# A change to a kernel

A Trainium2 kernel in raw Bass. Each change is traced through the code before it is run; then its result is given, and at the end why.

## The inputs

The reference program's inputs, by name, type and shape:

~~~text
x: float32 [8, 100, 512]
ctx_1024: float32 [8, 722, 512]
mask_BxS2_bk0: bool [8, 722]
g_xattn: float32 [2]
g_ffn: float32 [2]
L0_xattn_ln_x_g: float32 [512]
L0_xattn_ln_x_b: float32 [512]
L0_xattn_ln_l_g: float32 [512]
L0_xattn_ln_l_b: float32 [512]
L0_xattn_Wq: float32 [512, 1024]
L0_xattn_Wkv: float32 [512, 2048]
L0_xattn_Wout: float32 [1024, 512]
L0_xattn_ln_o_g: float32 [512]
L0_xattn_ln_o_b: float32 [512]
L0_ffn_router_w: float32 [512, 4]
L0_ffn_router_b: float32 [4]
L0_ffn_w1: float32 [4, 512, 2048]
L0_ffn_w3: float32 [4, 512, 2048]
L0_ffn_w2: float32 [4, 2048, 512]
L1_xattn_Wq: float32 [512, 512]
L1_xattn_bq: float32 [512]
L1_xattn_Wk: float32 [512, 512]
L1_xattn_bk: float32 [512]
L1_xattn_Wv: float32 [512, 512]
L1_xattn_bv: float32 [512]
L1_xattn_Wo: float32 [512, 512]
L1_xattn_bo: float32 [512]
L1_ffn_Wg: float32 [8, 512]
L1_ffn_W1: float32 [8, 1024, 512]
L1_ffn_W2: float32 [8, 1024, 512]
L1_ffn_W3: float32 [8, 512, 1024]
~~~

## The kernel

This version passes the check below. Parts that the changes do not touch are left out, as marked.

~~~python
import concourse.bass as bass
from concourse import mybir
from contextlib import ExitStack, contextmanager
F32 = mybir.dt.float32
F32R = mybir.dt.float32r
U8 = mybir.dt.uint8
ALU = mybir.AluOpType
ACT = mybir.ActivationFunctionType
AX = mybir.AxisListType
class Chain:
    def __init__(self, eng, sem):
        self.eng, self.sem, self.base, self.n = eng, sem, 1, 0
    def link(self, ins):
        self.n += 1
        ins.then_inc(self.sem, 1)
        self.eng.wait_ge(self.sem, self.base + self.n)
# ... lines 17 to 23 left out
        self.base, self.n = start + per * turns, 0
class RoutingAhead:
    def __init__(self, nc, name, ctx, x_shape, router_t, bias, logits):
        B, M, D = x_shape
        P = 128
        KD, E = D // P, router_t.shape[1]
        self.router_t, self.bias, self.experts = router_t, bias, E
        self.loads = 1 if bias is None else 2
        self.loaded, self.stored = (nc.alloc_semaphore(f"{name}_ahead_{n}") for n in ("loaded", "stored"))
        self.logits = logits[:, 0:B * E].rearrange("p (b e) -> p b e", e=E)
# ... lines 34 to 37 left out
    def load(self, eng):
        E = self.experts
        eng.dma_start(self.r_t[:, :, :], self.router_t.rearrange("(k p) e -> p k e", p=128), allow_slow_non_contiguous=True).then_inc(self.loaded, 16)
        if self.bias is not None:
            eng.dma_start(self.r_bias[:, :], self.bias.rearrange("(a e) -> a e", a=1).to_broadcast([128, E])).then_inc(self.loaded, 16)
def perceiver_attention(nc, ctx_rows, x_in, keep_mask, ln_x_g, ln_x_b, ln_l_g, ln_l_b, wq, wkv, wout,
                        ln_o_g, ln_o_b, gate, x_out, ahead):
    B, M, D = x_in.shape
    N = ctx_rows.shape[1]
    P = 128
# ... lines 48 to 64 left out
    BANK = 512
    PART = [(0, BANK), (BANK, KEYS - BANK)]
    NEED = [sum(1 for t in range(CT) if KCOLS[t] < c + n) for c, n in PART]
    HB = B // 2
# ... lines 69 to 73 left out
    HM = HB * M
    with ExitStack() as ctx:
        def sb(name, shape, dt=F32, where=ctx):
            return where.enter_context(nc.sbuf_tensor("a_" + name, shape, dt))
        def ps(name, shape):
            return ctx.enter_context(nc.psum_tensor("a_" + name, shape, F32))
        def sem(name):
            return nc.alloc_semaphore("a_" + name)
# ... lines 82 to 156 left out
        const_done = sem("const_done")
# ... lines 158 to 201 left out
        routed = sem("routed")
# ... lines 203 to 286 left out
        def _(sp):
# ... lines 288 to 291 left out
            def load_mask(b):
                sp.dma_start(mask_u8[0:M, :], keep_mask[b, :].rearrange("(a n) -> a n", a=1).to_broadcast([M, N])).then_inc(mask_loaded, 16)
            def load_latents(b):
                for dst, src in ((kvin_hi, lt_dram_hi), (kvin_lo, lt_dram_lo)):
                    for first, end, at in ((0, M, N),) if b % 2 == 0 else ((0, HD, KEYS - HD), (HD, M, N)):
                        sp.dma_start(dst[b % 2][:, :, at:at + end - first].bitcast(F32), src[b, :, :, first:end]).then_inc(lt_loaded, 16)
# ... lines 298 to 303 left out
            def store_queries(h):
                for dst, src in ((q_dram_hi, qs_hi), (q_dram_lo, qs_lo)):
                    sp.dma_start(dst[HB * h:HB * h + HB].rearrange("b p h m -> p b h m"), src[:, :, :, :].bitcast(F32)).then_inc(q_stored, 16)
# ... lines 307 to 309 left out
            for h in range(2):
                sp.dma_start(lat[0:M, HB * h:HB * h + HB, :], x_in[HB * h:HB * h + HB].rearrange("b p d -> p b d")).then_inc(l_loaded[h], 16)
# ... lines 312 to 315 left out
            for t, src in ((gain_x, ln_x_g), (bias_x, ln_x_b)):
                sp.dma_start(t[:, :], src.rearrange("(a n) -> a n", a=1).to_broadcast([P, D])).then_inc(x_gain_loaded, 16)
            for n in range(KD):
                load_weights(n)
            for t, src in ((gain_o, ln_o_g), (bias_o, ln_o_b)):
                sp.dma_start(t[:, :], src.rearrange("(a n) -> a n", a=1).to_broadcast([P, D])).then_inc(o_gain_loaded, 16)
            sp.dma_start(tanh_g[:, :], gate.to_broadcast([P, 1])).then_inc(o_gain_loaded, 16)
            ahead.load(sp)
            load_mask(0)
            sp.dma_start(res[0:M, :], x_in[0, :, :]).then_inc(res_loaded, 16)
# ... lines 326 to 348 left out
            for b in range(B):
# ... lines 350 to 361 left out
                if b:
                    sp.wait_ge(x_done, b)
                    sp.dma_start(x_out[b - 1, :, :], tail[0:M, :]).then_inc(x_stored, 16)
                    sp.dma_start(res[0:M, :], x_in[b, :, :]).then_inc(res_loaded, 16)
# ... lines 366 to 373 left out
            sp.dma_start(x_out[B - 1, :, :], tail[0:M, :]).then_inc(x_stored, 16)
# ... lines 375 to 378 left out
        def _(pool):
            pool.sem_inc(pool_chain, 1)
            own = Chain(pool, pool_chain)
            nc.gpsimd.memset(ident[:, :], 0.0).then_inc(const_done, 1)
            nc.gpsimd.memset(mean_var[:, :, :], 1.0).then_inc(const_done, 1)
            nc.gpsimd.memset(eps[:, :], EPS).then_inc(const_done, 1)
            nc.gpsimd.memset(probs[:, :, :], 0.0).then_inc(const_done, 1)
            nc.gpsimd.memset(mask_add[:, :], 0.0).then_inc(const_done, 1)
            pool.wait_ge(const_done, 1)
            nc.gpsimd.affine_select(out=ident[:, :], in_=ident[:, :], compare_op=ALU.not_equal, fill=1.0, base=0,
                                    pattern=[[-1, P]], channel_multiplier=1).then_inc(const_done, 1)
            def scale(p):
                for t in range(CT):
# ... lines 392 to 395 left out
                    nc.gpsimd.tensor_tensor(row, row, bias_x[0:n, :], ALU.add).then_inc(scaled_done, 1)
# ... lines 397 to 402 left out
            def add_bias(b):
                pool.wait_ge(res_loaded, 16 * (b + 1))
                nc.gpsimd.tensor_tensor(res[0:M, :], res[0:M, :], bias_o[0:M, :], ALU.add).then_inc(res_done, 1)
# ... lines 406 to 410 left out
        def _(act):
            act.wait_ge(const_done, 5)
# ... lines 413 to 455 left out
            def move_next(b):
                act.wait_ge(xt_ready, b + 1)
                if b:
                    act.wait_ge(routed, b)
# ... lines 460 to 531 left out
        def _(pe):
# ... lines 533 to 650 left out
            def route_next(b):
# ... lines 652 to 663 left out
                ins.then_inc(routed, 1)
# ... lines 665 to 673 left out
            pe.wait_ge(const_done, 6)
            for u in range(2 * KD):
                h, k = divmod(u, KD)
                pe.wait_ge(l_norm_done, HB * (h + 1))
# ... lines 678 to 743 left out
        def _(dve):
# ... lines 745 to 763 left out
            def normalise(tiles):
                for t in tiles:
                    n = CROWS[t]
                    nc.vector.tensor_scalar(rows[0:n, t, :], rows[0:n, t, :], mean_var[0:n, t, 0:1], rstd[0:n, t:t + 1],
                                            ALU.subtract, ALU.mult).then_inc(norm_done, 1)
# ... lines 769 to 774 left out
            def mask(i):
                dve.wait_ge(mask_loaded, 16 * (i + 1))
                nc.vector.tensor_scalar(mask_add[0:M, 0:N], mask_u8[0:M, :], 1.0, FAR, ALU.subtract, ALU.mult).then_inc(mask_done, 1)
                dve.wait_ge(mask_done, i + 1)
            def queries(u):
# ... lines 780 to 782 left out
                nc.vector.scalar_tensor_tensor(qs_lo[:, :, m, :], src, SCALE, qs_hi[:, :, m, :].bitcast(F32), ALU.mult, ALU.subtract).then_inc(q_lo_done, 1)
# ... lines 784 to 788 left out
            def maximum(n, x):
# ... lines 790 to 792 left out
                nc.vector.tensor_tensor_reduce(out=probs[0:M, x, 0:KEYS], in0=s_ps[0:M, x, 0:KEYS], in1=mask_add[0:M, :], scale=-1.0,
                                               scalar=3.0e38, op0=ALU.add, op1=ALU.min, accum_out=neg_max[0:M, x:x + 1]).then_inc(max_done, 1)
            def divide(n, x):
                dve.wait_ge(exp_done, 2 * n + x + 1)
                own.link(nc.vector.reciprocal(row_inv[0:M, x:x + 1], row_sum[0:M, x:x + 1]))
                nc.vector.tensor_scalar(probs[0:M, x, 0:KEYS], probs[0:M, x, 0:KEYS], row_inv[0:M, x:x + 1], None, ALU.mult).then_inc(p_done, 1)
# ... lines 799 to 823 left out
            def finish(i):
# ... lines 825 to 829 left out
                nc.vector.scalar_tensor_tensor(tail[0:M, :], tail[0:M, :], rstd[0:M, OUT:OUT + 1], res[0:M, :], ALU.mult, ALU.add).then_inc(x_done, 1)
# ... lines 831 to 836 left out
            def normalise_next(b):
                if b < B - 1:
                    dve.wait_ge(x_stored, 16 * b + 16)
                nc.vector.tensor_scalar(normal_of(b), tail[0:M, :], mean_var[0:M, NEXT_IN, 0:1], rstd[0:M, NEXT_IN:NEXT_IN + 1],
                                        ALU.subtract, ALU.mult).then_inc(xn_done, 1)
            def keep_logits(b):
                dve.wait_ge(routed, b + 1)
                if b == 0:
                    dve.wait_ge(ahead.loaded, 16 * ahead.loads)
                nc.vector.tensor_tensor(ahead.logits[0:M, b, :], route_bank(b)[0:M, 0:ahead.experts], ahead.r_bias[0:M, :], ALU.add).then_inc(route_sem(b), 1)
# ... lines 847 to 850 left out
            def low_latents(h):
                for k in range(KD):
                    dve.wait_ge(lt_hi_done, KD * h + k + 1)
                    at = (slice(0, P), k, slice(HM * h, HM * h + HM))
                    nc.vector.tensor_tensor(lt_lo[at], lat_t[at], lt_hi[at].bitcast(F32), ALU.subtract).then_inc(lt_lo_done, 1)
            for b in range(B):
                dve.wait_ge(l_loaded[b // HB], 16)
# ... lines 858 to 865 left out
            nc.vector.tensor_tensor(l_var[0:M, :], l_var[0:M, :], l_rstd[0:M, :], ALU.mult).then_inc(l_var_done, 1)
# ... lines 867 to 869 left out
            for b in range(B):
                nc.vector.tensor_scalar(lat[0:M, b, :], lat[0:M, b, :], l_mean_var[0:M, b, 0:1], l_rstd[0:M, b:b + 1],
                                        ALU.subtract, ALU.mult).then_inc(l_norm_done, 1)
            dve.wait_ge(const_done, 2)
# ... lines 874 to 895 left out
            for t in (gain_o, bias_o):
                nc.vector.tensor_scalar(t[:, :], t[:, :], tanh_g[:, 0:1], None, ALU.mult).then_inc(o_gain_done, 1)
            dve.wait_ge(const_done, 5)
            for i in range(B):
                for hp in range(PAIRS):
# ... lines 901 to 941 left out
                    for kind, *at in extras(i, hp):
                        if kind == "in":
                            prepare(*at)
# ... lines 945 to 963 left out
    nc.tensor.matmul(out, left_hi, right_lo, start=False, stop=False)
    return nc.tensor.matmul(out, left_lo, right_hi, start=False, stop=stop)
TOP = 2
def slots(tokens, experts):
    n = (TOP * tokens - experts) // 128 + experts
    return n + n % 2
# ... lines 970 to 975 stand in the diff
        KD, FG = D // P, HIDDEN // E
        def sb(n, shape, dt=F32, where=ctx):
            return where.enter_context(nc.sbuf_tensor(f"{name}_{n}", shape, dt))
        self.wab_hi = sb("wab_hi", [P, E, KD, 2 * FG], F32R)
        with ExitStack() as early:
            self.wab_raw = sb("wab_raw", [P, E, KD, 2 * FG], where=early)
# ... lines 982 to 984 left out
            self.at_row = sb("at_row", [P, B * TOP, P], F32R, where=front)
            self.in_slot = sb("in_slot", [P, B * TOP, 2, slots(tokens, E)], F32R, where=front)
        self.y_got = self.x_res = None
        if last:
            with ExitStack() as back:
                self.y_got = sb("y_got", [P, B, TOP, D], where=back)
# ... lines 991 to 997 stand in the diff
    PAD = B // 2
    KD = D // P
    E = routing.experts
    FG = HIDDEN // E
    FC = FG // P
    G = pieces.shape[0]
    PIECES = pieces.shape[1]
# ... lines 1005 to 1007 left out
    CORE, TAIL = core, SLOTS - core
    RING = 4
    BANK = 512
    DIRECT = min(core, LAST)
# ... lines 1012 to 1018 left out
    with ExitStack() as ctx:
        def sb(n, shape, dt=F32, where=ctx):
            return where.enter_context(nc.sbuf_tensor(f"{name}_{n}", shape, dt))
        def sem(n):
            return nc.alloc_semaphore(f"{name}_{n}")
        if tensors is None:
            tensors = ExpertTensors(nc, name, ctx, B, T, D, E, core, x_out is not None)
        wab_hi, wab_lo, x_hi, x_lo = tensors.wab_hi, tensors.wab_lo, tensors.x_hi, tensors.x_lo
        at_row, in_slot, y_got, x_res = tensors.at_row, tensors.in_slot, tensors.y_got, tensors.x_res
        logits = routing.logits
        wy_hi = sb("wy_hi", [P, E, FC, D], F32R)
        wy_lo = sb("wy_lo", [P, E, FC, D], F32R)
        y_acc = sb("y_acc", [P, CORE, D])
        raw = sb("raw", [P, RING, D])
        h_sb = sb("h_sb", [P, 2, FG])
        ident = sb("ident", [P, P])
        expert = sb("expert", [1, SLOTS + 1], U32)
# ... lines 1036 to 1042 stand in the diff
        free = [tensors.scratch[:, :]]
        def cut(*dims):
            n = 1
            for d in dims:
                n *= d
            piece, free[0] = free[0][:, 0:n], free[0][:, n:]
            if len(dims) == 2:
# ... lines 1050 to 1054 left out
        sums = [cut(PAD + B, E) for _ in range(4)]
        pos = cut(B, E)
        above, equal = (cut(B, E, E) for _ in range(2))
        before, starts_of = (cut(E, E) for _ in range(2))
        pos_f, offset = (cut(B, TOP) for _ in range(2))
        earlier = cut(P)
# ... lines 1061 to 1072 left out
        banks = ctx.enter_context(nc.psum_tensor(f"{name}_banks", [P, 8, BANK], F32))
# ... lines 1074 to 1079 left out
        y_scattered = sem("y_scattered") if handed is None else handed.scattered
# ... lines 1081 to 1083 left out
        const_done = sem("const_done")
# ... lines 1085 to 1156 left out
        def _(sp):
            for n in range(0, DIRECT, 2):
                sp.dma_start(y_acc[:, n:n + 2, :], pieces[0, n:n + 2, :, :].rearrange("c p d -> p c d")).then_inc(direct_loaded[n // 2], 16)
            def load(q, n):
                g, c = divmod(n, PIECES)
                if in_place(n):
                    if c == NEAR:
                        sp.wait_ge(h_ready[q], SIZE[q] * g)
                    if (c - NEAR) % PAIR == 0:
                        to = tensors.wab_raw[:, :, :, :].rearrange("p e k f -> p (e k f)")[:, BANK * c:BANK * (c + PAIR)].rearrange("p (c d) -> p c d", d=D)
                        sp.dma_start(to, pieces[g, c:c + PAIR, :, :].rearrange("c p d -> p c d")).then_inc(place_loaded[(c - NEAR) // PAIR][q], 16)
# ... lines 1168 to 1174 left out
                sp.dma_start(raw[:, slot % RING, :], pieces[g, c, :, :]).then_inc(raw_loaded[slot % RING][q], 16)
            sp.dma_start(tanh_g[:, :], gate.to_broadcast([P, 1])).then_inc(c_loaded, 16)
            def load_again():
                if x_out is not None:
                    sp.dma_start(x_res[0:M, :, :], x_in.rearrange("b p d -> p b d")).then_inc(x_again, 16)
# ... lines 1180 to 1225 left out
            for b in range(B):
                sp.wait_ge(x_done, b + 1)
                for at, first, end in ((0, 0, M - TURN), (M - TURN, M - TURN, M)) if b % 2 == 0 else ((TURN, 0, M - TURN), (0, M - TURN, M)):
                    sp.dma_start(x_out[b, at:at + end - first, :], x_res[first:end, b, :]).then_inc(x_stored, 16)
# ... lines 1230 to 1232 left out
        def _(pool):
            for q in range(2):
                pool.sem_inc(wlo_pool[q], LOW0)
            nc.gpsimd.memset(before, 1.0).then_inc(const_done, 1)
            nc.gpsimd.memset(earlier, 1.0).then_inc(const_done, 1)
            nc.gpsimd.memset(ones, 1.0).then_inc(const_done, 1)
            pool.wait_ge(const_done, 3)
            nc.gpsimd.affine_select(out=before, in_=before, compare_op=ALU.is_gt, fill=0.0, base=0,
                                    pattern=[[1, E], [-1, E]], channel_multiplier=0).then_inc(const_done, 1)
            nc.gpsimd.affine_select(out=earlier, in_=earlier, compare_op=ALU.is_gt, fill=0.0, base=0,
                                    pattern=[[1, P]], channel_multiplier=-1).then_inc(const_done, 1)
            for n in range(4):
                nc.gpsimd.memset(sums[n][:, 0:PAD, :], 0.0).then_inc(const_done, 1)
            nc.gpsimd.memset(table[:, :], 0.0).then_inc(const_done, 1)
            nc.gpsimd.memset(ident[:, :], 0.0).then_inc(const_done, 1)
            pool.wait_ge(const_done, 11)
            nc.gpsimd.affine_select(out=ident[:, :], in_=ident[:, :], compare_op=ALU.not_equal, fill=1.0, base=0,
                                    pattern=[[-1, P]], channel_multiplier=1).then_inc(const_done, 1)
# ... lines 1251 to 1257 left out
            def gather_rows(q):
                for s in range(SIZE[q]):
# ... lines 1260 to 1262 left out
                    nc.gpsimd.indirect_dma_start(y_acc[:, s, :], None, routing.xn_dram[:, :],
                                                 bass.IndirectOffsetOnAxis(ap=rows_at[:, 0, n:n + 1], axis=0)).then_inc(rows_loaded[n], 16)
# ... lines 1265 to 1284 left out
            if handed is not None:
                pool.sem_inc(handed.tail_done, 1)
        @block.scalar
        def _(act):
# ... lines 1289 to 1303 left out
            def group(q, g, turning):
                for s in range(SIZE[q]):
# ... lines 1306 to 1309 left out
                    nc.scalar.activation(h_sb[:, s % 2, :], banks[:, H + s % 2, 0:FG], ACT.Silu).then_inc(s_done[q], 1)
# ... lines 1311 to 1322 left out
            nc.scalar.activation(p_exp[0:M, :, :], p_exp[0:M, :, :], ACT.Exp).then_inc(exp_done, 1)
            act.wait_ge(c_loaded, 16)
            nc.scalar.activation(tanh_g[:, :], tanh_g[:, :], ACT.Tanh).then_inc(tanh_done, 1)
            act.wait_ge(const_done, 11)
# ... lines 1327 to 1346 left out
        def _(pe):
            pe.wait_ge(const_done, 5)
            nc.tensor.matmul(banks[:, CONST, 0:P], ones, earlier, start=True, stop=True)
            nc.tensor.matmul(banks[:, CONST, P:P + 1], earlier, ones[:, 0:1], start=True, stop=True).then_inc(iota_ready, 1)
            pe.wait_ge(chosen_done, 1)
            flat = "p b e -> p (b e)"
            nc.tensor.matmul(banks[:, POS, B * E:2 * B * E], ones[0:M, :], chosen[0:M, :, :].rearrange(flat), start=True, stop=True).then_inc(count_ready, 1)
            nc.tensor.matmul(banks[0:M, POS, 0:B * E], earlier[0:M, 0:M], chosen[0:M, :, :].rearrange(flat), start=True, stop=True).then_inc(count_ready, 1)
# ... lines 1355 to 1367 left out
            pe.wait_ge(const_done, 12)
# ... lines 1369 to 1394 left out
            def first_group(q, turning, experts):
                size = SIZE[q]
                with pe.Fori(0, 1):
# ... lines 1398 to 1400 left out
                    for s in range(size):
                        if turning:
                            pe.wait_ge(xlo_done[q], s + 1)
                        pe.wait_ge(wlo_dve[q], LOW0 + PER + PER * experts[s])
# ... lines 1405 to 1414 left out
            def other_groups(q, experts):
                size = SIZE[q]
                with pe.Fori(0, G - 2) as i:
                    g = i + 1
                    for s in range(size):
                        pe.wait_ge(wlo_pool[q], LOW0 + POOL_FIRST + PER + PIECES * i + PER * experts[s])
# ... lines 1421 to 1429 left out
                with pe.Fori(G - 2, G - 1) as i:
                    g = i + 1
                    for s in range(size):
                        pe.wait_ge(wlo_pool[q], LOW0 + POOL_FIRST + PER + PIECES * i + PER * experts[s])
                        hidden(q, g, s, experts[s])
# ... lines 1435 to 1439 left out
                        if s >= lead:
                            project(q, g, s - lead, experts[s - lead])
                    turn_hidden(q, g, size - 1)
                    for s in range(size - lead, size):
                        project(q, g, s, experts[s])
# ... lines 1445 to 1457 left out
        def _(dve):
            dve.sem_inc(chain, 1)
            for q in range(2):
                dve.sem_inc(h_done[q], H0)
                dve.sem_inc(lo_done[q], LO0)
                dve.sem_inc(add_done[q], ADD0)
# ... lines 1464 to 1477 stand in the diff
            dve.wait_ge(iota_ready, 1)
            own.link(nc.vector.tensor_copy(iota, banks[:, CONST, 0:P]))
            nc.vector.tensor_scalar(slot_at, iota[:, 0:SLOTS + 1], float(P), None, ALU.mult)
            nc.vector.tensor_scalar(row_at, iota, -float(P), None, ALU.add)
            own.link(nc.vector.tensor_copy(token, banks[:, CONST, P:P + 1]))
            nc.vector.tensor_scalar(unused_at, slot_at[:, 0:SLOTS], token[:, 0:1], float(1 + TOP * T), ALU.add, ALU.add)
            own.link(nc.vector.tensor_scalar(token_of[0:M, :], iota[0:M, 0:B], float(M), token[0:M, 0:1], ALU.mult, ALU.add))
            for k in range(TOP):
                ins = nc.vector.tensor_scalar(pair_of[0:M, :, k], token_of[0:M, :], float(TOP), float(k + 1), ALU.mult, ALU.add)
            own.link(ins)
            dve.wait_ge(const_done, 9)
            dve.wait_ge(count_ready, 2)
            each = slice(PAD, PAD + B)
            own.link(nc.vector.tensor_copy(sums[0][:, each, :], banks[:, POS, B * E:2 * B * E].rearrange("p (b e) -> p b e", e=E)))
            for n, d in enumerate((1, 2, 4)):
                own.link(nc.vector.tensor_tensor(sums[n + 1][:, each, :], sums[n][:, each, :], sums[n][:, PAD - d:PAD - d + B, :], ALU.add))
            total = sums[3][:, PAD + B - 1, :]
            own.link(nc.vector.tensor_tensor(filled, total.unsqueeze(2).to_broadcast([P, E, TILES]),
                                             slot_at[:, 0:TILES].unsqueeze(1).to_broadcast([P, E, TILES]), ALU.is_gt))
            own.link(nc.vector.tensor_reduce(count, filled, axis=AX.X, op=ALU.add))
            own.link(nc.vector.tensor_tensor(starts_of, before, count.unsqueeze(1).to_broadcast([P, E, E]), ALU.mult))
            own.link(nc.vector.tensor_reduce(start, starts_of, axis=AX.X, op=ALU.add))
            own.link(nc.vector.tensor_tensor(end, start, count, ALU.add))
            own.link(nc.vector.tensor_tensor(passed, iota[:, 0:SLOTS].unsqueeze(2).to_broadcast([P, SLOTS, E]), end.unsqueeze(1).to_broadcast([P, SLOTS, E]), ALU.is_ge))
            own.link(nc.vector.tensor_reduce(expert_f, passed, axis=AX.X, op=ALU.add))
            nc.vector.tensor_scalar(expert[:, 0:SLOTS], expert_f[0:1, :], float(E - 1), None, ALU.min).then_inc(expert_done, 1)
            own.link(nc.vector.tensor_tensor(pos[0:M, :, :], banks[0:M, POS, 0:B * E].rearrange("p (b e) -> p b e", e=E),
                                             sums[3][0:M, PAD - 1:PAD - 1 + B, :], ALU.add))
            own.link(nc.vector.scalar_tensor_tensor(pos[0:M, :, :], start[0:M, :].unsqueeze(1).to_broadcast([M, B, E]), float(P),
                                                    pos[0:M, :, :], ALU.mult, ALU.add))
            for k in range(TOP):
                own.link(nc.vector.scalar_tensor_tensor(work[0:M, :, :], rank[0:M, :, :], float(k), pos[0:M, :, :], ALU.is_equal, ALU.mult))
                own.link(nc.vector.tensor_reduce(pos_f[0:M, :, k], work[0:M, :, :], axis=AX.X, op=ALU.add))
# ... lines 1511 to 1523 left out
            for n in range(TOP):
                i = slice(B * n, B * n + B)
                nc.vector.tensor_tensor(at_row[0:M, i, :], row_at[0:M, :].unsqueeze(1).to_broadcast(ROWS),
                                        passing[:, i].unsqueeze(2).to_broadcast(ROWS), ALU.is_equal).then_inc(at_row_done, 1)
# ... lines 1528 to 1535 left out
            nc.vector.tensor_copy(rows_at[:, 0, :], banks[:, CONST, 0:SLOTS]).then_inc(rows_done, 1)
# ... lines 1537 to 1548 left out
            def add(q, g, s):
                n = SIZE[q] * g + s
                dve.wait_ge(y_ready[q], n + 1)
                if g == 0:
                    nc.vector.tensor_copy(y_acc[:, s, :], banks[:, Y + s % 4, :]).then_inc(add_done[q], 1)
                else:
                    dve.wait_ge(add_done[q], ADD0 + n - SIZE[q] + 1)
                    nc.vector.tensor_tensor(y_acc[:, s, :], y_acc[:, s, :], banks[:, Y + s % 4, :], ALU.add).then_inc(add_done[q], 1)
            def group(q, g, turning):
                size = SIZE[q]
                for s in range(size):
                    n = size * g + s
                    dve.wait_ge(s_done[q], n + 1)
                    nc.vector.tensor_tensor(h_sb[:, s % 2, :], h_sb[:, s % 2, :], banks[:, H + s % 2, FG:2 * FG], ALU.mult).then_inc(h_done[q], 1)
# ... lines 1563 to 1614 left out
class ContextAhead:
    def __init__(self, nc, ctx, over, tokens, ctx_pieces, wk_t, wv_t):
        self.ctx_pieces, self.wk_t, self.wv_t = ctx_pieces, wk_t, wv_t
        KD, P, self.width = ctx_pieces.shape[1:]
        W = wk_t.shape[2]
        PIECE = KD * self.width
        def sb(n, shape, dt=F32, where=ctx):
            return where.enter_context(nc.sbuf_tensor("ahead_" + n, shape, dt))
# ... lines 1623 to 1656 left out
    def load_part(self, eng, c, part):
        KD = self.ctx_pieces.shape[1]
# ... lines 1659 to 1665 left out
class SumsAhead:
    RING = 4
    def __init__(self, nc, ctx, x_in, y_pairs, core):
        B, M, D = x_in.shape
        P = 128
        self.core, self.x_in, self.y_pairs, self.M = core, x_in, y_pairs, M
        self.y_got = ctx.enter_context(nc.sbuf_tensor("sums_y_got", [P, self.RING, TOP, D], F32))
        self.x_mid = ctx.enter_context(nc.sbuf_tensor("sums_x_mid", [P, B, D], F32))
        self.y_more = ctx.enter_context(nc.sbuf_tensor("sums_y_more", [P, B - self.RING, TOP, D], F32))
# ... lines 1675 to 1679 left out
    def load_stream(self, eng):
        R = self.RING
        for h in range(2):
            for p in PARTS:
                eng.dma_start(self.x_mid[p, R * h:R * h + R, :], self.x_in[R * h:R * h + R, p, :].rearrange("b p d -> p b d")).then_inc(self.x_loaded[h], 16)
    def load_half(self, eng, h):
        M = self.M
        for b in range(self.RING * h, self.RING * h + self.RING):
# ... lines 1688 to 1694 stand in the diff
    HD = D // H
    KD = D // P
    QH = P // HD
    HH = H // 2
    T = B * M
    HT = T // 2
    HB = B // 2
    BJ = ahead.width // QH
    J = BJ // B
    BANK = 512
    RING = sums.RING
    EPS = 1e-5
    SCALE = HD ** -0.5
    with ExitStack() as ctx:
        def sb(n, shape, dt=F32, where=ctx):
            return where.enter_context(nc.sbuf_tensor("g_" + n, shape, dt))
        def sem(n):
            return nc.alloc_semaphore("g_" + n)
        with ExitStack() as early:
            first_lo = sb("first_lo", [P, RING, TOP, D], F32R, where=early)
        sb("sums", [P, (RING * TOP + B) * D])
        y_got, x_mid, sums_of, x_loaded, y_loaded = sums.y_got, sums.x_mid, sums.of, sums.x_loaded, sums.y_loaded
# ... lines 1717 to 1725 left out
        s_max = sb("s_max", [P, 2, 2, HH])
        s_sum = sb("s_sum", [P, 2, 2, HH])
        tanh_g = sb("tanh_g", [P, 1])
        eps = sb("eps", [P, 1])
        ident = sb("ident", [P, P])
        stats = sb("stats", [P, B, 6])
# ... lines 1732 to 1737 stand in the diff
        q_late = ahead.flat[2][:, 0:KD * HT].rearrange("p (k t) -> p k t", t=HT)
        q_t = [[*(ahead.rest_x[:, HT * k:HT * k + HT] for k in range(KD - 1)), ahead.rest_w[:, 0:HT]], [q_late[:, k, :] for k in range(KD)]]
        probs = ahead.flat[2][:, KD * T:KD * T + 2 * H * J].rearrange("p (u n) -> p u n", u=2)
        probs_t = [t[:, 0:H * M] for t in ahead.last]
        x_next = [t[:, KD * T:KD * T + HB * D].rearrange("p (b d) -> p b d", d=D) for t in ahead.flat[0:2]]
        room = [t[:, :, :].rearrange("p k n -> p (k n)") for t in (ahead.wk, ahead.wv)]
        fits = room[0].shape[1] // (KD * M)
        next_t = [room[b // fits][:, KD * M * (b % fits):KD * M * (b % fits + 1)].rearrange("p (k q) -> p k q", q=M) for b in range(B)]
        v_nat = y_got[:, :, :, :].rearrange("p u k d -> p (u k) d")
        banks = ctx.enter_context(nc.psum_tensor("g_banks", [P, 8, BANK], F32))
        S, VN, TP, O, Y = 0, 4, 4, 6, 7
# ... lines 1749 to 1752 left out
        const_done = sem("const_done")
# ... lines 1754 to 1784 left out
        out_ready = sem("out_ready")
        x_done = sem("x_done")
        x_stored = sem("x_stored")
        next_var = sem("next_var")
        next_std = sem("next_std")
        next_norm = sem("next_norm")
# ... lines 1791 to 1796 stand in the diff
        bank_use = {}
        for kind, n in (("k", 0), ("v", 0), *(("x", b) for b in range(HB)), ("k", 1), ("v", 1), *(("q", m) for m in range(KD)),
                        ("k", 2), ("v", 2), *(("x", b) for b in range(HB, B)), *(("q", m) for m in range(KD, 2 * KD)),
                        ("k", 3), ("v", 3)):
            bank_use[kind, n] = len(bank_use)
        BANK_USES = len(bank_use) // 4
        assert len(bank_use) % 4 == 0
        def fill_bank(*key):
            return banks[:, bank_use[key] % 4, :]
        def fill_free(*key):
            return bank_free[bank_use[key] % 4]
        def s_banks(n):
            return banks[0:M, S + 2 * (n % 2):S + 2 * (n % 2) + 2, :]
        block = ctx.enter_context(nc.Block())
        @block.sync
        def _(sp):
            sp.dma_start(bias[:, :, :], bias_qkv).then_inc(bias_loaded, 16)
            sp.wait_ge(sums.tail_done, 1)
            sp.wait_ge(sums.scattered, 16 * sums.core)
            sums.load_half(sp, 0)
            sp.dma_start(wq_raw[:, :, :], wq_t).then_inc(wq_loaded, 16)
            ahead.load_piece(sp, 1)
            sums.load_half(sp, 1)
# ... lines 1820 to 1822 left out
            sp.dma_start(wo_raw[:, :, :], wo_t).then_inc(wo_loaded, 16)
            sp.dma_start(tanh_g[:, :], gate.to_broadcast([P, 1])).then_inc(c_loaded, 16)
            sp.dma_start(bo_b[0:M, :], bo.rearrange("(a n) -> a n", a=1).to_broadcast([M, D])).then_inc(c_loaded, 16)
            routing.load(sp)
            def store_normal(group):
                for b in group:
                    sp.wait_ge(next_norm, b + 1)
                    sp.dma_start(routing.xn_dram[M * b:M * b + M, :], x_next[b // HB][0:M, b % HB, :]).then_inc(routing.stored, 16)
            for b in range(B):
                sp.wait_ge(x_done, b + 1)
                sp.dma_start(x_out[b, :, :], x_mid[0:M, b, :]).then_inc(x_stored, 16)
                if b == 5:
                    store_normal(GROUPS[0])
                if b == 6:
                    store_normal(GROUPS[1])
            store_normal(GROUPS[2])
            sp.wait_ge(x_stored, 16 * B)
            sp.wait_ge(routing.stored, 16 * B)
        @block.gpsimd
        def _(pool):
            nc.gpsimd.memset(ident[:, :], 0.0).then_inc(const_done, 1)
            nc.gpsimd.memset(eps[:, :], EPS).then_inc(const_done, 1)
            pool.wait_ge(const_done, 2)
# ... lines 1846 to 1851 stand in the diff
                nc.gpsimd.tensor_tensor(x_mid[0:M, b, :], x_mid[0:M, b, :], bo_b[0:M, :], ALU.add).then_inc(base_done, 1)
        @block.scalar
        def _(act):
            act.wait_ge(bias_loaded, 16)
            nc.scalar.activation(q_bias[:, :], bias[:, 0, :], ACT.Copy, scale=SCALE).then_inc(q_bias_done, 1)
            def move_keys(c):
                act.wait_ge(kv_ready, 2 * c + 1)
                for r in range(QH):
                    p = slice(HD * r, HD * r + HD)
# ... lines 1861 to 1866 left out
            def deviations(h):
                act.wait_ge(var_done, h + 1)
                b = slice(HB * h, HB * h + HB)
# ... lines 1870 to 1885 left out
            act.wait_ge(const_done, 2)
# ... lines 1887 to 1903 left out
            def element(b):
# ... lines 1905 to 1907 left out
                nc.scalar.activation(v_nat[0:J, b, :], banks[0:J, VN + b % 4, :], ACT.Copy).then_inc(vn_done, 1)
# ... lines 1909 to 1911 left out
            def move_t(n, r):
# ... lines 1913 to 1915 left out
                nc.scalar.activation(probs_t[n % 2][0:J, 4 * M * r:4 * M * r + 4 * M], banks[0:J, TP + r % 2, 0:4 * M], ACT.Copy).then_inc(t_done, 1)
# ... lines 1917 to 1920 left out
            def move_next(b):
                act.wait_ge(next_turned, b + 1)
                nc.scalar.activation(next_t[b], banks[:, b % 3, :].rearrange("p (k q) -> p k q", q=P)[:, :, 0:M], ACT.Copy).then_inc(next_moved, 1)
# ... lines 1924 to 1952 left out
        def _(pe):
# ... lines 1954 to 1988 left out
            pe.wait_ge(const_done, 3)
# ... lines 1990 to 2005 left out
            def scores(n):
                if n >= 2:
                    pe.wait_ge(sub_done, n - 1)
                for c in range(KD):
                    at = QH * J * (c % 2)
# ... lines 2011 to 2019 left out
            def attend(n):
# ... lines 2021 to 2023 left out
                for h in range(H):
                    p, c = HD * (h % QH), M * (h // QH)
                    ins = nc.tensor.matmul(banks[p:p + HD, O, c:c + M], v_nat[0:J, n, HD * h:HD * h + HD], probs_t[n % 2][0:J, M * h:M * h + M],
                                           start=True, stop=True)
                ins.then_inc(o_ready, 1)
            def project(n):
# ... lines 2030 to 2034 left out
                t = slice(M * n, M * n + M)
                for k in range(KD):
                    ins = three(nc, banks[0:M, Y, :], xn_hi[:, k, t], xn_lo[:, k, t], wo_hi[:, k, :], wo_lo[:, k, :], k == 0, k == KD - 1)
                ins.then_inc(out_ready, 1)
            def turn_next(b):
# ... lines 2040 to 2043 left out
                for k in range(KD):
                    ins = nc.tensor.transpose(banks[:, b % 3, P * k:P * k + M], x_next[b // HB][0:M, b % HB, P * k:P * k + P], ident[0:M, 0:M])
                ins.then_inc(next_turned, 1)
            def route_next(b):
                if b == 0:
                    pe.wait_ge(routing.loaded, 16 * routing.loads)
                pe.wait_ge(next_moved, b + 1)
                E = routing.experts
                for k in range(KD):
                    ins = nc.tensor.matmul(banks[0:M, ROUTED, E * b:E * b + E], next_t[b][:, k, :], routing.r_t[:, k, :], start=(k == 0), stop=(k == KD - 1))
                ins.then_inc(routed, 1)
# ... lines 2055 to 2060 stand in the diff
            for n in range(4):
                pe.wait_ge(bank_free[n], BANK_USES)
            for b in range(4):
                element(b)
            scores(0)
            for b in range(4, B):
                element(b)
# ... lines 2068 to 2086 left out
        def _(dve):
            dve.sem_inc(chain, 1)
            own = Chain(dve, chain)
            def combine(b):
# ... lines 2091 to 2093 left out
                for k in range(TOP):
                    own.link(nc.vector.scalar_tensor_tensor(x_mid[0:M, b, :], sums_of(b)[:, k, :], gates[0:M, b, k:k + 1], x_mid[0:M, b, :],
# ... lines 2096 to 2102 left out
            def normalise(h):
# ... lines 2104 to 2106 left out
                for b in range(b0, b0 + HB):
                    nc.vector.tensor_scalar(x_norm[h][0:M, b - b0, :], x_mid[0:M, b, :], mean_var[0:M, b, 0:1], rstd[0:M, b:b + 1],
                                            ALU.subtract, ALU.mult).then_inc(norm_done, 1)
# ... lines 2110 to 2122 left out
            for b in range(HB):
                low_query_weights(b)
                low_tokens(b)
            for b in range(HB, B):
# ... lines 2127 to 2131 left out
            for b in range(HB, B):
                low_tokens(b)
            def rows(t, n):
                return t[0:M, n % 2, :, :].unsqueeze(3).to_broadcast([M, 2, HH, J])
            def lower(n):
                s = s_banks(n)[:, :, 0:HH * J].rearrange("p r (h j) -> p r h j", j=J)
                dve.wait_ge(s_ready, n + 1)
                own.link(nc.vector.tensor_reduce(s_max[0:M, n % 2, :, :], s, axis=AX.X, op=ALU.max))
# ... lines 2140 to 2142 left out
            def divide(n):
# ... lines 2144 to 2146 left out
                own.link(nc.vector.tensor_reduce(total, p, axis=AX.X, op=ALU.add))
                own.link(nc.vector.reciprocal(total, total))
                nc.vector.tensor_tensor(p, p, rows(s_sum, n), ALU.mult).then_inc(p_done, 1)
            def finish(n):
                dve.wait_ge(out_ready, n + 1)
                dve.wait_ge(base_done, n + 1)
                nc.vector.scalar_tensor_tensor(x_mid[0:M, n, :], banks[0:M, Y, :], tanh_g[0:M, 0:1], x_mid[0:M, n, :],
                                               ALU.mult, ALU.add).then_inc(x_done, 1)
            def low_output(n):
                dve.wait_ge(ohi_done, n + 1)
# ... lines 2157 to 2162 stand in the diff
                ins = nc.vector.bn_aggr(mean_var[0:M, b, :], stats[0:M, b, :])
                if any(b == group[-1] for group in GROUPS):
                    ins.then_inc(next_var, 1)
            def next_normal(g):
                group = GROUPS[g]
                at = slice(group[0], group[-1] + 1)
                dve.wait_ge(next_std, g + 1)
                own.link(nc.vector.reciprocal(rstd[0:M, at], std[0:M, at]))
                for b in group:
                    nc.vector.tensor_scalar(x_next[b // HB][0:M, b % HB, :], x_mid[0:M, b, :], mean_var[0:M, b, 0:1], rstd[0:M, b:b + 1],
                                            ALU.subtract, ALU.mult).then_inc(next_norm, 1)
# ... lines 2174 to 2179 left out
                nc.vector.tensor_tensor(wo_lo[:, k, :], wo_raw[:, k, :], wo_hi[:, k, :].bitcast(F32), ALU.subtract).then_inc(wo_lo_done, 1)
            dve.wait_ge(tanh_done, 1)
            nc.vector.tensor_scalar(bo_b[0:M, :], bo_b[0:M, :], tanh_g[0:M, 0:1], None, ALU.mult).then_inc(bo_done, 1)
            for n in range(B):
                if n + 2 < B:
                    lower(n + 2)
# ... lines 2186 to 2191 stand in the diff
                if n:
                    next_moments(n - 1)
                if n == 7:
                    next_normal(1)
# ... lines 2196 to 2203 stand in the diff
                    g_wq_t, g_wk_t, g_wv_t, g_wo_t, g_bias, g_bo, g_ctx,
                    m_wg_t, f_pieces, m_pieces, out):
    B, M, D = x.shape
    P = 128
    x1, x3 = (nc.dram_tensor(f"x_after_{n}", x.shape, F32, kind="Internal").ap() for n in (1, 3))
    y1, y2 = (nc.dram_tensor(f"y_{n}", [1 + TOP * B * M + P * slots(B * M, w.shape[1]), D], F32, kind="Internal").ap()
              for n, w in enumerate((f_router_w, m_wg_t)))
    with ExitStack() as ctx:
        logits = ctx.enter_context(nc.sbuf_tensor("logits", [P, B * m_wg_t.shape[1]], F32))
# ... lines 2213 to 2218 stand in the diff
        least = -(-B * M * TOP // P)
        even = m_wg_t.shape[1] * -(-B * M * TOP // m_wg_t.shape[1] // P)
        with nc.cleanup_on_exit(), ExitStack() as held:
            with ExitStack() as early:
                tensors = ExpertTensors(nc, "f", early, B, B * M, D, f_router_b.shape[0], least + least % 2, False)
            ahead = ContextAhead(nc, held, (tensors.wab_hi, tensors.wab_lo, tensors.x_hi, tensors.x_lo), B * M, g_ctx, g_wk_t, g_wv_t)
# ... lines 2225 to 2234 stand in the diff
        "L0_ffn_router_w", "L0_ffn_router_b",
        "g_wq_t", "g_wk_t", "g_wv_t", "g_wo_t", "g_bias_qkv", "L1_xattn_bo", "g_ctx",
        "m_wg_t", "f_pieces", "m_pieces"]
def weight_pieces(np, w_a, w_b, w_y):
    E, D, F = w_a.shape
    P = 128
    KD, FG = D // P, HIDDEN // E
    G, FC = F // FG, FG // P
    ab = np.stack([np.asarray(w).reshape(E, KD, P, G, FG) for w in (w_a, w_b)], axis=4)
    ab = ab.transpose(3, 2, 0, 1, 4, 5).reshape(G, P, -1, D).transpose(0, 2, 1, 3)
    y = np.asarray(w_y).reshape(E, G, FC, P, D).transpose(1, 0, 2, 3, 4).reshape(G, E * FC, P, D)
    return np.ascontiguousarray(np.concatenate([ab, y], axis=1))
def context_pieces(np, rows, heads, together):
    B, N, D = rows.shape
    P = 128
    J, C = N // heads, heads // together
    a = rows[:, 0:J * heads, :].reshape(B, J, C, together, D // P, P)
    return np.ascontiguousarray(a.transpose(2, 4, 5, 3, 0, 1).reshape(C, D // P, P, together * B * J))
def kernel(**inputs):
# ... lines 2254 to 2259 left out
    inputs["f_pieces"] = weight_pieces(_np, inputs["L0_ffn_w1"], inputs["L0_ffn_w3"], inputs["L0_ffn_w2"])
    inputs["m_pieces"] = weight_pieces(_np, *(_np.swapaxes(_np.asarray(inputs["L1_ffn_" + w]), 1, 2) for w in ("W1", "W2", "W3")))
    for n in "qkvo":
        inputs[f"g_w{n}_t"] = _np.asarray(inputs["L1_xattn_W" + n]).T.reshape(4, 128, 512).transpose(1, 0, 2)
    inputs["g_bias_qkv"] = _np.stack([_np.asarray(inputs["L1_xattn_b" + n]).reshape(-1, 128).T for n in "qkv"], axis=1)
    inputs["m_wg_t"] = _np.asarray(inputs["L1_ffn_Wg"]).T
    inputs["g_ctx"] = context_pieces(_np, _np.asarray(inputs["ctx_1024"]), 16, 4)
    rolled = _np.array(inputs["x"])
    rolled[1::2] = _np.roll(rolled[1::2], -TURN, axis=1)
# ... lines 2269 to 2272 left out
        args.append(nc.dram_tensor(name, a.shape, _mybir.dt.from_np(a.dtype), kind="ExternalInput").ap())
# ... lines 2274 to 2277 left out
~~~

## The check

Each version is built for the chip and then run in the instruction-level simulator with its race detector on. The run must end, and the outputs must be finite and agree with the reference within bounds. A version can fail by a data race, a semaphore race, a deadlock, NaN or inf, wrong values, a read of memory that it has not written, or a refusal by the build. The simulator fills memory that was never written with NaN and refuses most reads of bytes that still belong to an earlier tile.

## Change 1, to the kernel above

~~~diff
--- before.py
+++ after.py
@@ -970,6 +970,15 @@
 HIDDEN = 1024
 TURN = 36
 PARTS = (slice(0, 96), slice(96, 100))
+def order_experts(nc, own, logits, above, equal, before, rank):
+    M, B, E = logits.shape
+    other = logits.unsqueeze(2).to_broadcast([M, B, E, E])
+    this = logits.unsqueeze(3).to_broadcast([M, B, E, E])
+    nc.vector.tensor_tensor(above, other, this, ALU.is_gt)
+    own.link(nc.vector.tensor_tensor(equal, other, this, ALU.is_equal))
+    own.link(nc.vector.tensor_tensor(equal, equal, before.unsqueeze(1).to_broadcast([M, B, E, E]), ALU.mult))
+    own.link(nc.vector.tensor_tensor(above, above, equal, ALU.add))
+    return nc.vector.tensor_reduce(rank, above, axis=AX.X, op=ALU.add)
 class ExpertTensors:
     def __init__(self, nc, name, ctx, B, tokens, D, E, core, last):
         P = 128
@@ -991,7 +1000,7 @@
                 self.x_res = sb("x_res", [P, B, D], where=back)
         self.x_hi = sb("x_hi", [P, core, KD, P], F32R)
         self.x_lo = sb("x_lo", [P, core, KD, P], F32R)
-def gated_experts(nc, name, x_in, routing, pieces, gate, gates, y_pairs, x_out, core, tensors=None, ahead=None, handed=None):
+def gated_experts(nc, name, x_in, routing, pieces, gate, gates, ranks, y_pairs, x_out, core, tensors=None, ahead=None, handed=None):
     B, M, D = x_in.shape
     P = 128
     T = B * M
@@ -1036,7 +1045,9 @@
         rows_at = sb("rows_at", [P, 2, SLOTS], U32)
         tanh_g = sb("tanh_g", [P, 1])
         table = sb("table", [1, 2])
-        p_exp, rank, work = (sb(n, [P, B, E]) for n in ("p_exp", "rank", "work"))
+        both_ranks = [ranks[:, B * E * n:B * E * n + B * E].rearrange("p (b e) -> p b e", e=E) for n in range(2 if x_out is None else 1)]
+        rank, p_exp = both_ranks if x_out is None else (both_ranks[0], sb("p_exp", [P, B, E]))
+        work = sb("work", [P, B, E])
         l_max, p_sum = (sb(n, [P, B]) for n in ("l_max", "p_sum"))
         ht_hi = sb("ht_hi", [P, CORE, FC, P], F32R)
         ht_lo = sb("ht_lo", [P, CORE, FC, P], F32R)
@@ -1464,14 +1475,9 @@
                 dve.sem_inc(wlo_dve[q], LOW0)
             own = Chain(dve, chain)
             dve.wait_ge(const_done, 4)
-            other = logits[0:M, :, :].unsqueeze(2).to_broadcast([M, B, E, E])
-            this = logits[0:M, :, :].unsqueeze(3).to_broadcast([M, B, E, E])
             picked = chosen[0:M, :, :]
-            nc.vector.tensor_tensor(above[0:M, :, :, :], other, this, ALU.is_gt)
-            own.link(nc.vector.tensor_tensor(equal[0:M, :, :, :], other, this, ALU.is_equal))
-            own.link(nc.vector.tensor_tensor(equal[0:M, :, :, :], equal[0:M, :, :, :], before[0:M, :, :].unsqueeze(1).to_broadcast([M, B, E, E]), ALU.mult))
-            own.link(nc.vector.tensor_tensor(above[0:M, :, :, :], above[0:M, :, :, :], equal[0:M, :, :, :], ALU.add))
-            own.link(nc.vector.tensor_reduce(rank[0:M, :, :], above[0:M, :, :, :], axis=AX.X, op=ALU.add))
+            if x_out is None:
+                own.link(order_experts(nc, own, logits[0:M, :, :], above[0:M, :, :, :], equal[0:M, :, :, :], before[0:M, :, :], rank[0:M, :, :]))
             nc.vector.tensor_scalar(picked, rank[0:M, :, :], TOP - 0.5, None, ALU.is_lt).then_inc(chosen_done, 1)
             own.link(nc.vector.tensor_reduce(l_max[0:M, :], logits[0:M, :, :], axis=AX.X, op=ALU.max))
             nc.vector.tensor_tensor(p_exp[0:M, :, :], logits[0:M, :, :], l_max[0:M, :].unsqueeze(2).to_broadcast([M, B, E]), ALU.subtract).then_inc(shift_done, 1)
@@ -1688,7 +1694,7 @@
             rows = self.y_pairs[1 + TOP * M * b:1 + TOP * M * (b + 1), :].rearrange("(m k) d -> m (k d)", k=TOP)
             for p in PARTS:
                 eng.dma_start(self.of(b).rearrange("p k d -> p (k d)")[p, :], rows[p, :]).then_inc(self.y_loaded[b], 16)
-def strided_attention(nc, x_in, y_pairs, gates, ahead, sums, wq_t, bias_qkv, wo_t, bo, gate, x_out, routing):
+def strided_attention(nc, x_in, y_pairs, gates, ranks, ahead, sums, wq_t, bias_qkv, wo_t, bo, gate, x_out, routing):
     B, M, D = x_in.shape
     P = 128
     H = 16
@@ -1732,6 +1738,10 @@
         mean_var = sb("mean_var", [P, B, 2])
         std = sb("std", [P, B])
         rstd = sb("rstd", [P, B])
+        E = routing.experts
+        before = sb("before", [P, E, E])
+        above, equal = (sb(n, [P, HB, E, E]) for n in ("above", "equal"))
+        rank = ranks[:, 0:B * E].rearrange("p (b e) -> p b e", e=E)
         xn_hi, xn_lo = ahead.xn_hi, ahead.xn_lo
         x_norm = [y_got[:, :, 0, :], ahead.flat[0][:, KD * T:KD * T + HB * D].rearrange("p (b d) -> p b d", d=D)]
         first_lo = first_lo[:, :, 1, 0:HT]
@@ -1791,6 +1801,7 @@
         next_turned = sem("next_turned")
         next_moved = sem("next_moved")
         routed = sem("routed")
+        logits_moved = sem("logits_moved")
         chain = sem("chain")
         ROUTED = 3
         GROUPS = ((0, 1, 2, 3), (4, 5), (6, 7))
@@ -1846,6 +1857,10 @@
             nc.gpsimd.affine_select(out=ident[:, :], in_=ident[:, :], compare_op=ALU.not_equal, fill=1.0, base=0,
                                     pattern=[[-1, P]], channel_multiplier=1).then_inc(const_done, 1)
             nc.gpsimd.memset(k_bd[:, :, :, :], 0.0).then_inc(zero_k, 1)
+            nc.gpsimd.memset(before[:, :, :], 1.0).then_inc(const_done, 1)
+            pool.wait_ge(const_done, 4)
+            nc.gpsimd.affine_select(out=before[:, :, :], in_=before[:, :, :], compare_op=ALU.is_gt, fill=0.0, base=0,
+                                    pattern=[[1, E], [-1, E]], channel_multiplier=0).then_inc(const_done, 1)
             pool.wait_ge(bo_done, 1)
             for b in range(B):
                 pool.wait_ge(norm_done, b + 1)
@@ -2055,6 +2070,8 @@
             def route_group(g):
                 for n, b in enumerate(GROUPS[g]):
                     turn_next(b)
+                    if n == 1 and g:
+                        pe.wait_ge(logits_moved, g)
                     if n:
                         route_next(b - 1)
                 route_next(GROUPS[g][-1])
@@ -2157,6 +2174,14 @@
                 t = slice(M * n, M * n + M)
                 nc.vector.tensor_tensor(xn_lo[:, :, t], banks[:, O, 0:KD * M].rearrange("p (k q) -> p k q", q=M), xn_hi[:, :, t].bitcast(F32),
                                         ALU.subtract).then_inc(olo_done, 1)
+            def order(g):
+                group = GROUPS[g]
+                at = slice(group[0], group[-1] + 1)
+                dve.wait_ge(routed, group[-1] + 1)
+                dve.wait_ge(const_done, 5)
+                nc.vector.tensor_copy(routing.logits[0:M, at, :], banks[0:M, ROUTED, E * group[0]:E * (group[-1] + 1)].rearrange("p (b e) -> p b e", e=E)).then_inc(logits_moved, 1)
+                dve.wait_ge(logits_moved, g + 1)
+                own.link(order_experts(nc, own, routing.logits[0:M, at, :], above[0:M, 0:len(group), :, :], equal[0:M, 0:len(group), :, :], before[0:M, :, :], rank[0:M, at, :]))
             def next_moments(b):
                 dve.wait_ge(x_done, b + 1)
                 own.link(nc.vector.bn_stats(stats[0:M, b, :], x_mid[0:M, b, :]))
@@ -2186,6 +2211,8 @@
                     divide(n + 2)
                 if n == 6:
                     next_normal(0)
+                if n == 7:
+                    order(0)
                 if n:
                     finish(n - 1)
                 low_output(n)
@@ -2196,8 +2223,8 @@
             finish(B - 1)
             next_moments(B - 1)
             next_normal(2)
-            dve.wait_ge(routed, B)
-            nc.vector.tensor_copy(routing.logits[0:M, :, :], banks[0:M, ROUTED, 0:B * routing.experts].rearrange("p (b e) -> p b e", e=routing.experts))
+            order(1)
+            order(2)
 def flamingo_layers(nc, x, ctx_1024, mask_BxS2_bk0, g_xattn, g_ffn,
                     a_ln_x_g, a_ln_x_b, a_ln_l_g, a_ln_l_b, a_wq, a_wkv, a_wout, a_ln_o_g, a_ln_o_b,
                     f_router_w, f_router_b,
@@ -2213,6 +2240,7 @@
         route1 = RoutingAhead(nc, "f", ctx, x.shape, f_router_w, f_router_b, logits)
         route2 = RoutingAhead(nc, "m", ctx, x.shape, m_wg_t, None, logits)
         gates = ctx.enter_context(nc.sbuf_tensor("gates", [P, B, TOP], F32))
+        ranks = ctx.enter_context(nc.sbuf_tensor("ranks", [P, B * m_wg_t.shape[1]], F32))
         with nc.cleanup_on_exit():
             perceiver_attention(nc, ctx_1024, x, mask_BxS2_bk0, a_ln_x_g, a_ln_x_b, a_ln_l_g, a_ln_l_b, a_wq, a_wkv, a_wout,
                                 a_ln_o_g, a_ln_o_b, g_xattn[0:1], x1, route1)
@@ -2225,10 +2253,10 @@
             with ExitStack() as early:
                 sums = SumsAhead(nc, early, x1, y1, least + least % 2)
             with nc.cleanup_on_exit():
-                gated_experts(nc, "f", x1, route1, f_pieces, g_ffn[0:1], gates, y1, None, least + least % 2, tensors, ahead, sums)
-            strided_attention(nc, x1, y1, gates, ahead, sums, g_wq_t, g_bias, g_wo_t, g_bo, g_xattn[1:2], x3, route2)
+                gated_experts(nc, "f", x1, route1, f_pieces, g_ffn[0:1], gates, ranks, y1, None, least + least % 2, tensors, ahead, sums)
+            strided_attention(nc, x1, y1, gates, ranks, ahead, sums, g_wq_t, g_bias, g_wo_t, g_bo, g_xattn[1:2], x3, route2)
         with nc.cleanup_on_exit():
-            gated_experts(nc, "m", x3, route2, m_pieces, g_ffn[1:2], gates, y2, out, even)
+            gated_experts(nc, "m", x3, route2, m_pieces, g_ffn[1:2], gates, ranks, y2, out, even)
 _INS = ["x_rolled", "ctx_1024", "mask_BxS2_bk0", "g_xattn", "g_ffn",
         "L0_xattn_ln_x_g", "L0_xattn_ln_x_b", "L0_xattn_ln_l_g", "L0_xattn_ln_l_b", "L0_xattn_Wq", "L0_xattn_Wkv",
         "L0_xattn_Wout", "L0_xattn_ln_o_g", "L0_xattn_ln_o_b",
~~~

### Trace

1. Hunks in order.
 - `order_experts` is added: the five DVE ops of the old inline code, with three links inside and the reduce returned.
 - `gated_experts` takes `ranks`. `rank` (and `p_exp` when `x_out is None`) become views of it; `work` and the second call's `p_exp` stay local.
 - Its DVE body orders experts only when `x_out is None`.
 - `strided_attention` gets `before`, `above`, `equal`, a `rank` view and semaphore `logits_moved`.
 - Pool adds a memset and an affine_select of `before`, taking `const_done` to 5.
 - PE `route_group` waits on `logits_moved`.
 - DVE gets `order(g)`: `order(0)` at n == 7, `order(1)` and `order(2)` at the end, replacing the single copy of bank ROUTED.
 - `ranks` is allocated outside and passed to all three calls.

2. Helper against the old code. Old: `above` unlinked, then links on `equal`, `equal`, `above`, and on the `rank` reduce. New: three links inside and `own.link(order_experts(...))` outside, so four in the same sequence. `above` is written unlinked, but the following `equal` op on the same FIFO engine carries the awaited increment, and the later add comes after that wait. Operands are [M, n, E, E] views, and the shape comes from `logits[0:M, ...]`, so M, B, E unpack from three dims. In `order(1)` n is 2, and `above[0:M, 0:2, :, :]` matches. Equivalent.

3. Do the two halves of `ranks` fit in the "f" call? The width is B * E_m. The views need 2 * B * E_f. `banks[:, H + s % 2, FG:2 * FG]` inside a 512 bank needs FG <= 256, so E_f >= 4. The input list gives the expert counts: 4 (`L0_ffn_router_w`) and 8 (`L1_ffn_Wg`). With 4 and 8 the halves are columns 0:32 and 32:64 of 64. `logits[:, 0:B * E]` of a buffer sized by E_m already points to E_f being the smaller. Nothing printed contradicts the fit.

4. Does the "m" call read a written `rank`? It uses `ranks[:, 0:B * E]`, rows 0:M, E = E_m. `strided_attention` writes the identical view `ranks[:, 0:B * E]` with E = `routing.experts`, over groups 0:4, 4:6, 6:8, so all eight b are covered. The last reduce is linked, and DVE reads it later on the same engine. `before` is still made and awaited in "m" (`const_done` 4), because `starts_of` needs it. `chosen_done` still follows the read of `rank`.

5. Old users of `ranks` before `order(0)`: in "f", `p_exp` is written by DVE and by ACT's Exp, which increments `exp_done`; the DVE wait on it is in left-out lines. The printed rank readers are DVE ops, early in that stage. Overwriting happens on DVE near the end of the next stage, and each of those reads has a linked or incremented successor. No printed reader remains.

6. `const_done` in `strided_attention`. Memsets of `ident` and `eps` give 2, the affine_select 3, the `before` memset 4, wait 4, then affine 5. Can PE's wait at 3 be met by the `before` memset instead of the first affine? Both are Pool instructions on a strict FIFO queue, with `k_bd`'s memset between them, so the third increment belongs to the affine. The second affine reads `before` only after wait 4. DVE reads `before` after wait 5, the total.

7. Bank 3 traffic. `turn_next` uses b % 3, banks 0 to 2; `v_nat` uses 4 to 7. Bank 3 is written by odd scores and by routing. `scores(7)` is consumed by `lower(7)`, issued at DVE n = 5, before `next_normal(0)` at n = 6, whose output the first `turn_next` transposes.
 - g = 0: route 0 to 3, `routed` = 4; `order(0)` waits 4, copies columns 0:4E, `logits_moved` = 1.
 - g = 1: turn 4, turn 5, PE waits 1, then route 4 and 5, `routed` = 6; `order(1)` copies, giving 2.
 - g = 2: turn 6, turn 7, PE waits 2, route 6 and 7, `routed` = 8; `order(2)` copies, giving 3.
 Every PE write to the bank is separated from the DVE read in both directions. Each group has at least two members, so `n == 1` always occurs. The Trainium skill's PSUM page says start clears bits and not data, so copied or still unread columns keep their values; within a group the b chains run one after another.

8. Can the waits form a cycle? `order(1)` is issued after `next_normal(2)`, so PE's wait for 2 does not hold back the `next_norm` values that `turn_next(6)` and `turn_next(7)` need. PE's wait for 1 depends on `order(0)`, issued before `next_normal(1)` at the end of n = 7.
 `order(0)` itself blocks DVE at n = 7 until `routed` is 4, ahead of `finish(6)` and `low_output(7)`. It is satisfiable if PE runs `route_group(0)` before the projection that needs `low_output(7)` (n = 7), and ACT runs `move_next(0..3)` without waiting on later DVE work. `next_normal(0)` is already issued at n = 6, and `divide(7)` at n = 5, so the inputs exist. The PE main loop (2068 to 2086) and the ACT loop (1924 to 1952) are left out; the point stays open, with the printed lines showing no cycle. SP's store of group 0 after `x_done` 6 agrees with an early first group.

9. Reuse inside `order`. `above` and `equal` hold HB = 4 groups, enough for GROUPS[0]. Group 1 overwrites `above` after group 0's linked reduce. `logits` columns are read after `dve.wait_ge(logits_moved, g + 1)`, each value reached only by DVE's own ordered increments.

10. Space and aliasing. "f" with E = 4 gains 256 bytes and drops 128 + 128. "m" gains 256 and drops its 256-byte `rank`. The strided stage gains 256 + 256 + 1024 + 1024 = 2560 bytes; its total cannot be formed. Does Pool's early memset of `before` land on `y_more` or on `y_acc`? The sums block fills 32 KiB, and `ident`, allocated ahead of `before` on the same stack, is memset at the very start without a wait. Those regions are contiguous, so memory beyond `ident` lies past them too. The outer 256-byte shift moves the overlay `g_sums` and `sums_y_got` alike.

11. Legality: bank 3 is copied by `tensor_copy` in fp32 to SBUF with one PSUM input, and Pool touches only SBUF. Both are allowed.

12. Weighing. No certain fault appears. The riskiest new access is DVE's read of bank 3 between routing groups, closed by `pe.wait_ge(logits_moved, g)` and `dve.wait_ge(routed, group[-1] + 1)`. The residual risks are a deadlock at `order(0)` through the unprinted PE order, then SBUF space in the strided stage. The forecast is a pass.

Verdict before the run: it passes the check (chance of passing: 77 in 100).

### Result

The version passed the check. It also gave the right result on a Trainium2 chip.

## Why change 1 passed

A near version failed with a data race:

~~~text
PsumBankConflict: PSUM bank conflict (core 0): PE WRITE(g_banks) and the earlier DVE READ(g_banks) both use PSUM bank 3, partitions 0-31, and nothing orders them: the earlier instruction is DVE instruction #1746 and engine PE is only synchronized with DVE instructions through #1745.
Prior Instruction I-21244 : DVE TensorCopy wait:S[g_const_done]>=5 out=[dt.float32@logits_set:[[64, 100], [1, 32]]] in=[dt.float32@g_banks_set+1536:[[4096, 100], [1, 32]]]  update:S[g_chain]++1
[cut]
~~~

From that version to this one:

~~~diff
--- before.py
+++ after.py
@@ -1802,4 +1802,5 @@
         next_moved = sem("next_moved")
         routed = sem("routed")
+        logits_moved = sem("logits_moved")
         chain = sem("chain")
         ROUTED = 3
@@ -2070,4 +2071,6 @@
                 for n, b in enumerate(GROUPS[g]):
                     turn_next(b)
+                    if n == 1 and g:
+                        pe.wait_ge(logits_moved, g)
                     if n:
                         route_next(b - 1)
@@ -2177,5 +2180,6 @@
                 dve.wait_ge(routed, group[-1] + 1)
                 dve.wait_ge(const_done, 5)
-                own.link(nc.vector.tensor_copy(routing.logits[0:M, at, :], banks[0:M, ROUTED, E * group[0]:E * (group[-1] + 1)].rearrange("p (b e) -> p b e", e=E)))
+                nc.vector.tensor_copy(routing.logits[0:M, at, :], banks[0:M, ROUTED, E * group[0]:E * (group[-1] + 1)].rearrange("p (b e) -> p b e", e=E)).then_inc(logits_moved, 1)
+                dve.wait_ge(logits_moved, g + 1)
                 own.link(order_experts(nc, own, routing.logits[0:M, at, :], above[0:M, 0:len(group), :, :], equal[0:M, 0:len(group), :, :], before[0:M, :, :], rank[0:M, at, :]))
             def next_moments(b):
@@ -2208,4 +2212,6 @@
                 if n == 6:
                     next_normal(0)
+                if n == 7:
+                    order(0)
                 if n:
                     finish(n - 1)
@@ -2215,5 +2221,4 @@
                 if n == 7:
                     next_normal(1)
-                    order(0)
             finish(B - 1)
             next_moments(B - 1)
~~~

The place most easily broken is PSUM bank 3, `ROUTED = 3`. PE writes its logits in three groups, and DVE now copies each group's logits out after that group.

The near version's message names the DVE `TensorCopy` reading at offset 1536 (3 x 512) with 32 columns (4 x 8 logits), which is `order(0)`. That copy incremented only `g_chain`, on which no printed PE line waits. It stood after `next_normal(1)`. PE was synchronized through #1745 and the copy was #1746, so PE's wait likely ended at the last `next_norm` increment of `next_normal(1)`. The conflicting write is likely the first `route_next(4)` matmul; the message does not print it.

Now the copy carries `.then_inc(logits_moved, 1)`. Before the first `route_next` of groups 1 and 2, PE executes `pe.wait_ge(logits_moved, g)`. The move of `order(0)` ahead of `next_normal(1)` also puts that copy before the increments PE needs for group 1. It does nothing for group 2, because `order(1)` follows `next_normal(2)`. There the `logits_moved` wait is the only printed order. The move without the wait is not run.

The deciding rule is in the message and the Trainium skill's PSUM page: two engines on one bank and quadrant must be ordered, even at different columns. In the old kernel one copy waited for `routed` to reach `B`, after the last routing matmul.

The trace in hindsight. The forecast was right. Step 7 decided it: `logits_moved` and `routed` order bank 3 in both directions.

False words: step 7, "`v_nat` uses 4 to 7": `v_nat` is an SBUF view of `y_got`, and banks 4 to 7 are `banks[0:J, VN + b % 4, :]`. Step 7 also says that bank 3 is written by odd scores and by routing, but `fill_bank` hands out banks 0 to 3 earlier in the stage; PE waits for `bank_free[n]` to reach `BANK_USES` before the first `element`. Step 9, "hold HB = 4 groups": they hold 4 batch entries, the size of the largest group.

Step 3 used 4 and 8 experts, which the input list gives; the message's row step of 64 (8 x 8) and count of 32 (4 x 8) also show the 8. Step 5 rested on a left-out DVE wait, step 8 on the left-out PE and ACT loops. Step 10's "Those regions are contiguous" was a guess about placement. The pass settles, for the simulated schedule, the deadlock and space doubts.

To carry over. When one final evacuation of a PSUM bank is split into several between matmul groups, check that the matmul engine waits on each copy before its next write to that bank, even into other columns, and that the awaited increment comes from the copy or from something ordered after it.
